# A change to a kernel

A Trainium2 kernel in raw Bass. Each change is traced through the code before it is run; then its result is given, and at the end why.

## The inputs

From the reference program:

~~~python
kernel_name = 'mk_perceiver_d2_seqx_r4_3cf217'
~~~

The reference program's inputs, by name, type and shape:

~~~text
x: float32 [128, 32, 256]
ctx_1024: float32 [128, 257, 256]
mask_BxSxS2_ik1: int32 [128, 32, 257]
L0_xattn_Wq: float32 [256, 256]
L0_xattn_bq: float32 [256]
L0_xattn_Wk: float32 [256, 256]
L0_xattn_bk: float32 [256]
L0_xattn_Wv: float32 [256, 256]
L0_xattn_bv: float32 [256]
L0_xattn_Wo: float32 [256, 256]
L0_xattn_bo: float32 [256]
L0_attn_W_in: float32 [512, 256]
L0_attn_conv_w: float32 [256, 3]
L0_attn_W_x: float32 [96, 256]
L0_attn_W_dt: float32 [256, 64]
L0_attn_b_dt: float32 [256]
L0_attn_A_log: float32 [256, 16]
L0_attn_D_param: float32 [256]
L0_attn_W_C: float32 [256, 16]
L0_attn_W_out: float32 [256, 256]
L0_ffn_w1: float32 [1024, 256]
L0_ffn_b1: float32 [1024]
L0_ffn_w2: float32 [256, 1024]
L0_ffn_b2: float32 [256]
L1_xattn_Wq: float32 [256, 256]
L1_xattn_Wk: float32 [256, 256]
L1_xattn_Wv: float32 [256, 256]
L1_xattn_Wo: float32 [256, 256]
L1_attn_w_qkv: float32 [256, 768]
L1_attn_w_proj: float32 [256, 256]
L1_attn_b_proj: float32 [256]
L1_ffn_switch_w: float32 [256, 8]
L1_ffn_switch_b: float32 [8]
L1_ffn_w1: float32 [8, 256, 1024]
L1_ffn_b1: float32 [8, 1024]
L1_ffn_w2: float32 [8, 1024, 256]
L1_ffn_b2: float32 [8, 256]
~~~

## The kernel

This version passes the check below. Parts that the changes do not touch are left out, as marked.

~~~python
from contextlib import ExitStack
import numpy as np
import concourse.bass as bass
from concourse import mybir
F32 = mybir.dt.float32
F16 = mybir.dt.float16
F8 = mybir.dt.float8e4
BF16 = mybir.dt.bfloat16
I32 = mybir.dt.int32
U32 = mybir.dt.uint32
ALU = mybir.AluOpType
ACT = mybir.ActivationFunctionType
AX = mybir.AxisListType
P = 128
D = 256
NB, T, S2 = 128, 32, 257
TOK = NB * T
# ... lines 18 to 25 left out
def wait(eng, sem, value):
    if isinstance(value, int) and value <= 0:
        return
    eng.wait_ge(sem, value)
# ... lines 30 to 55 left out
    def sem(self, name):
        sem = self.ctx.enter_context(self.nc.semaphore(f"{self.name}_{name}"))
        self.numbers.append(sem.num)
        return sem
# ... lines 60 to 120 left out
class LayerNorm:
    def __init__(self, sp, xres, norm):
        self.xres, self.norm, self.done = xres, norm, sp.sem("xn_done")
    def __call__(self, dve, g, out):
        at = bass.ds(g, 1)
        dve.tensor_scalar(out, self.xres[:, bass.ds(g * D, D)], self.norm["mean"][:, at], self.norm["rstd"][:, at],
                          ALU.subtract, ALU.mult).then_inc(self.done, 1)
def masked_attention(nc, d, xres, con, norm):
    RG, LAST = 2, S2 - 1
    SC = 0.25 / (WS * WS)
    NK, NV, NP, NW = 4, 4, 3, 3
    with ExitStack() as ctx:
        sp = Space(nc, ctx, "x0")
        sb, ps, sem = sp.sb, sp.ps, sp.sem
        pre = "L0_xattn_"
        W = {k: (sb(f"w{k}h", [P, C, D], F16), sb(f"w{k}l", [P, C, D], F16)) for k in "qkvo"}
        begin_layer(nc, "x0w", xres, norm, [(d[pre + "W" + k], *W[k], WS) for k in "qkvo"])
        def parts(name, shape, turns):
            return [(sb(f"{name}h{n}", shape, F16), sb(f"{name}l{n}", shape, F16)) for n in range(turns)]
# ... lines 140 to 159 left out
        pT = [sb(f"pT{n}", [P, 2, 512], F32) for n in range(NW)]
# ... lines 161 to 187 left out
        SLOTS = range(NB + 2 * GB)
# ... lines 189 to 201 left out
        def _(sync):
# ... lines 203 to 208 left out
            def load(g):
                wait(sync, ctx_split, (g - 1) * GB)
                sync.dma_start(ctx32[g % 2][:], d["ctxT"][g][:, :, :, 0:LAST]).then_inc(ctx_in[g % 2], 16)
# ... lines 212 to 216 left out
            load(0)
            load_mask(0)
            load(1)
            for g in range(1, NT):
                if g + 1 < NT:
                    load(g + 1)
                load_mask(g)
        @block.gpsimd
        def _(pool):
# ... lines 226 to 276 left out
            for b in SLOTS:
# ... lines 278 to 288 left out
        def _(pe):
# ... lines 290 to 296 left out
            def last_keys():
                pe.wait_ge(last_lo, 1)
                for h in range(C):
                    last = products(psK[:, h * NB:(h + 1) * NB],
                                    [part(W["k"], lambda w: w[:, cc, h * P:(h + 1) * P]) for cc in range(C)],
                                    [part(lastp, lambda x: x[:, cc, :]) for cc in range(C)])
                last.then_inc(kx_mm, 1)
                for h in range(C):
                    last = products(psV[:, h * NB:(h + 1) * NB],
                                    [part(W["v"], lambda w: w[:, cc, h * P:(h + 1) * P]) for cc in range(C)],
                                    [part(lastp, lambda x: x[:, cc, :]) for cc in range(C)])
# ... lines 308 to 315 left out
            def queries(g):
                pe.wait_ge(xn_lo, g + 1)
                for h in range(C):
                    last = products(psA[:, h * P:(h + 1) * P],
                                    [part(W["q"], lambda w: w[:, c, h * P:(h + 1) * P]) for c in range(C)],
# ... lines 321 to 342 left out
            def output(g):
                pe.wait_ge(ob_lo, g + 1)
                wait(pe, last_done, min(g + 3, NT))
                products(psA, [part(obp, lambda o: o[:, c, :]) for c in range(C)],
                         [part(W["o"], lambda w: w[:, c, :]) for c in range(C)]).then_inc(wo_mm, 1)
            def keys(b):
# ... lines 349 to 352 left out
                for h in range(C):
                    last = products(psK[:, h * LAST:(h + 1) * LAST],
                                    [part(W["k"], lambda w: w[:, cc, h * P:(h + 1) * P]) for cc in range(C)],
                                    [part(ctxp[b // GB % 2], lambda x: x[:, b % GB, cc, :]) for cc in range(C)])
                last.then_inc(k_mm, 1)
            def values(b):
# ... lines 359 to 361 left out
                for kt in range(2):
                    last = products(psV[:, kt * D:(kt + 1) * D],
                                    [part(ctxp[b // GB % 2], lambda x: x[:, b % GB, cc, kt * P:(kt + 1) * P]) for cc in range(C)],
                                    [part(W["v"], lambda w: w[:, cc, :]) for cc in range(C)])
# ... lines 366 to 390 left out
            def attend(b):
# ... lines 392 to 396 left out
                for kt in range(2):
                    for c in range(C):
                        to = (c * 2 + b % 2) * P
                        for r in range(RG):
                            s = r * C + c
                            last = pe.matmul(psO[64 * r:64 * r + 64, to:to + P],
                                             V[b % NV][:, kt, c * P + 64 * r:c * P + 64 * r + 64],
                                             pT[b % NW][:, kt, s * P:(s + 1) * P],
# ... lines 405 to 412 left out
            for b in SLOTS:
# ... lines 414 to 430 left out
        def _(act):
# ... lines 432 to 460 left out
            def take_pT(b):
                act.wait_ge(t_mm, b + 1)
                wait(act, pv_mm, b - NW + 1)
                act.activation(pT[b % NW][:, 0, :], psT[:, 0:512], ACT.Copy).then_inc(pt_first, 1)
# ... lines 465 to 496 left out
            for b in SLOTS:
# ... lines 498 to 511 left out
        def _(dve):
# ... lines 513 to 539 left out
            def take_pT(b):
                dve.wait_ge(t_mm, b + 1)
                wait(dve, pv_mm, b - NW + 1)
                dve.tensor_copy(pT[b % NW][:, 1, :], psT[:, 512:1024]).then_inc(pt_second, 1)
# ... lines 544 to 605 left out
            for b in SLOTS:
# ... lines 607 to 627 left out
def sigmoid_attention(nc, d, xres, con, norm):
    RG, LAST = 2, S2 - 1
    SC = 0.25 / (WS * WS)
    with ExitStack() as ctx:
        sp = Space(nc, ctx, "x1")
        sb, ps, sem = sp.sb, sp.ps, sp.sem
        pre = "L1_xattn_"
        W = {k: (sb(f"w{k}h", [P, C, D], F16), sb(f"w{k}l", [P, C, D], F16)) for k in "qkvo"}
        begin_layer(nc, "x1w", xres, norm, [(d[pre + "W" + k], *W[k], WS) for k in "qkvo"])
        def parts(name, shape, turns):
            return [(sb(f"{name}h{n}", shape, F16), sb(f"{name}l{n}", shape, F16)) for n in range(turns)]
# ... lines 639 to 644 left out
        vxr = [sb(f"vxr{n}", [64, GB, D], F16) for n in range(2)]
        vxm = [sb(f"vxm{n}", [64, GB, D], F16) for n in range(2)]
        own_head, head_sum = sb("own_head", [64, D], F16), sb("head_sum", [P, C, 64], F32)
# ... lines 648 to 654 left out
        px3 = [sb(f"px3_{n}", [64, P], F16) for n in range(2)]
        oT = [sb(f"oT{n}", [P, C, GB, T], F32) for n in range(2)]
        (obp,) = parts("ob", [P, C, P], 1)
        vx_dram = nc.dram_tensor("x1_vx", (2, NB, D), F16, kind="Internal").ap()
# ... lines 659 to 677 left out
        def run(eng, body):
            for i in range(LASTI + 1):
                body(i)
        def exists(i, c, off):
            return not isinstance(i, int) or 0 <= i * 8 + c + off < NB
# ... lines 683 to 693 left out
        def _(sync):
# ... lines 695 to 697 left out
            def load(i, gp):
                g = i * 2 + gp
                wait_apart(sync, ctx_split, (g - 1) * GB, sync_passed)
                sync.dma_start(ctx32[gp][:], d["ctxT"][bass.ds(g, 1)].rearrange("a p j c s -> (a p) j c s")[:, :, :, 0:LAST])\
                    .then_inc(ctx_in[gp], 16)
            def load_vx(i, gp):
                g = i * 2 + gp
                wait_apart(sync, vxm_ready, g - 1, sync_passed)
                for r in range(4):
                    src = vx_dram[r % 2:r % 2 + 1, bass.ds(g * GB, GB), :].to_broadcast([16, GB, D])
                    sync.dma_start(vxr[gp][16 * r:16 * r + 16], src).then_inc(vxr_in[gp], 16)
            load(0, 0)
            load(0, 1)
# ... lines 711 to 714 left out
            def body(i):
                for gp in range(2):
                    if not (isinstance(i, int) and i == 0):
                        load(i, gp)
                    load_vx(i, gp)
            run(sync, body)
        @block.gpsimd
        def _(pool):
# ... lines 723 to 756 left out
            def body(i):
                for c in range(8):
                    j = c % 4
                    if not exists(i, c - j, 4):
                        continue
                    after = (i + c // 4, 1 - c // 4)
                    split(*after, j)
                    if j == 2:
                        spread(*after)
                    if j == 3:
                        own_rows(*after)
            run(pool, body)
        @block.tensor
        def _(pe):
# ... lines 771 to 777 left out
            def last_keys():
                pe.wait_ge(last_lo, 1)
                for h in range(C):
                    last = products(psK[:, h * NB:(h + 1) * NB],
                                    [part(W["k"], lambda w: w[:, cc, h * P:(h + 1) * P]) for cc in range(C)],
                                    [part(lastp, lambda x: x[:, cc, :]) for cc in range(C)])
                last.then_inc(kx_mm, 1)
                products(psV[:, 0:D], [part(lastp, lambda x: x[:, cc, :]) for cc in range(C)],
                         [part(W["v"], lambda w: w[:, cc, :]) for cc in range(C)]).then_inc(vx_mm, 1)
# ... lines 787 to 794 left out
            def queries(i, gp):
                g = i * 2 + gp
                pe.wait_ge(xn_lo, g + 1)
                for h in range(C):
                    last = products(psA[:, h * P:(h + 1) * P],
                                    [part(W["q"], lambda w: w[:, c, h * P:(h + 1) * P]) for c in range(C)],
# ... lines 801 to 809 left out
            def output(i, gp):
# ... lines 811 to 816 left out
                products(psA, [part(obp, lambda o: o[:, c, :]) for c in range(C)],
                         [part(W["o"], lambda w: w[:, c, :]) for c in range(C)]).then_inc(wo_mm, 1)
# ... lines 819 to 824 left out
            def keys(i, c):
# ... lines 826 to 830 left out
                for h in range(C):
                    last = products(psK[:, h * LAST:(h + 1) * LAST],
                                    [part(W["k"], lambda w: w[:, cc, h * P:(h + 1) * P]) for cc in range(C)],
                                    [part(ctxp[gp], lambda x: x[:, j, cc, :]) for cc in range(C)])
                last.then_inc(k_mm, 1)
            def values(i, c):
# ... lines 837 to 840 left out
                for kt in range(2):
                    last = products(psV[:, kt * D:(kt + 1) * D],
                                    [part(ctxp[gp], lambda x: x[:, j, cc, kt * P:(kt + 1) * P]) for cc in range(C)],
                                    [part(W["v"], lambda w: w[:, cc, :]) for cc in range(C)])
# ... lines 845 to 894 left out
            def body(i):
                for c in range(8):
                    scores(i, c)
                    if exists(i, c, 2):
                        keys(*at(i, c, 2))
                    turn(i, c)
                    if exists(i, c, -2):
                        attend(*at(i, c, -2))
                    if exists(i, c, 1):
                        values(*at(i, c, 1))
            run(pe, body)
# ... lines 906 to 909 left out
        def _(act):
# ... lines 911 to 969 left out
            def body(i):
                for c in range(8):
                    j, ahead = c % 4, (i + c // 4, 1 - c // 4)
                    if c % 2 == 0 and exists(i, c, -4):
                        extract(*at(i, c, -4))
                    hi_v(i, c)
                    probs(i, c)
                    hi_pT(i, c)
                    if j == 2 and exists(i, c, -6):
                        hi_ob(i - (1 - c // 4), 1 - c // 4)
                    if exists(i, c, 2):
                        hi_k(*at(i, c, 2))
                    if j < 3 and exists(i, c - j, 4):
                        (hi_xn, hi_q, last_probs)[j](*ahead)
            run(act, body)
# ... lines 985 to 988 left out
        def _(dve):
# ... lines 990 to 997 left out
            def lo_q(i, gp):
# ... lines 999 to 1002 left out
                for c in range(C):
                    last = dve.tensor_tensor(
                        qx[:, c, :].rearrange("p (j q) -> p j q", q=T),
                        psA[:, c * P:(c + 1) * P].rearrange("p (j q) -> p j q", q=T),
                        kx[:, c, bass.ds(g * GB, GB)].unsqueeze(2).to_broadcast([P, GB, T]), ALU.mult)
# ... lines 1008 to 1045 left out
            def residual(i, gp):
                g = i * 2 + gp
                dve.wait_ge(wo_mm, g + 1)
                row = xres[:, bass.ds(g * D, D)]
# ... lines 1050 to 1062 left out
            def body(i):
                for c in range(8):
                    j, ahead = c % 4, (i + c // 4, 1 - c // 4)
                    if c % 2 == 0 and exists(i, c, -4):
                        extract(*at(i, c, -4))
                    lo_v(i, c)
                    lo_pT(i, c)
                    if j == 2 and exists(i, c, -6):
                        lo_ob(i - (1 - c // 4), 1 - c // 4)
                    if exists(i, c, 2):
                        lo_k(*at(i, c, 2))
                    if j < 3 and exists(i, c - j, 4):
                        (lo_xn, lo_q, lo_px)[j](*ahead)
                    if j == 3 and exists(i, c, -7):
                        residual(i - (1 - c // 4), 1 - c // 4)
                    if j == 3 and exists(i, c, 5):
                        ln(i + 1, c // 4)
            run(dve, body)
# ... lines 1081 to 1084 left out
def quantized_ffn(nc, d, xres, con, norm):
    SPAN, HC = 4, 8
    NI = NT // 8
    with ExitStack() as ctx:
        sp = Space(nc, ctx, "f0")
        sb, ps, sem = sp.sb, sp.ps, sp.sem
        W1 = (sb("w1h", [P, C, 1024], F16), sb("w1l", [P, C, 1024], F16))
        begin_layer(nc, "f0w", xres, norm, [(d["L0_ffn_w1"], *W1, WS)])
        w2, w2q = sb("w2", [P, HC, D], F32), sb("w2q", [P, HC, D], F8)
        b1 = sb("b1", [P, HC], F32)
        b2, b2q = sb("b2", [P, D], F32), sb("b2q", [P, D], F16)
        xn = sb("xn", [P, D], F32)
        xnp = [(sb(f"xnh{n}", [P, C, SPAN * P], F16), sb(f"xnl{n}", [P, C, SPAN * P], F16)) for n in range(2)]
        hid = [sb(f"hid{n}", [P, HC, SPAN * P], F8) for n in range(2)]
        y16 = [sb(f"y16_{n}", [P, D], F16) for n in range(2)]
# ... lines 1100 to 1106 left out
        h_mm, h_done, y_mm, y_done, x_done = sem("h_mm"), sem("h_done"), sem("y_mm"), sem("y_done"), sem("x_done")
        block = ctx.enter_context(nc.Block())
        LASTI = NI - 1
        def run(eng, body):
            for i in range(LASTI + 1):
                body(i)
# ... lines 1113 to 1117 left out
        def _(sync):
            sync.dma_start(w2[:], d["L0_ffn_w2"].rearrange("(k p) o -> p k o", p=P)).then_inc(const_in, 16)
            sync.dma_start(b1[:], d["L0_ffn_b1"]).then_inc(const_in, 16)
            sync.dma_start(b2[:], d["L0_ffn_b2"].rearrange("(a n) -> a n", a=1).to_broadcast([P, D])).then_inc(const_in, 16)
        @block.tensor
        def _(pe):
# ... lines 1124 to 1130 left out
            def hidden(i, c, k):
                gp = c // SPAN
                pe.wait_ge(xn_lo, i * 8 + (gp + 1) * SPAN)
                done = i * 16 + (gp * HC + k)
                wait(pe, h_done, done - 3)
                prods = [p for cc in range(C) for p in split_products(
                    (W1[0][:, cc, k * P:(k + 1) * P], W1[1][:, cc, k * P:(k + 1) * P]),
                    (xnp[gp][0][:, cc, :], xnp[gp][1][:, cc, :]))]
                for m, (a, b) in enumerate(prods):
                    last = pe.matmul(psH[k % 4][:], a, b, start=m == 0, stop=m == len(prods) - 1)
                last.then_inc(h_mm, 1)
# ... lines 1142 to 1153 left out
            def body(i):
                for c in range(8):
                    if ahead(i, c):
                        xnT(i, c + SPAN)
                    for k in (2 * (c % SPAN), 2 * (c % SPAN) + 1):
                        hidden(i, c, k)
                    if behind(i, c):
                        out(i, c)
            run(pe, body)
# ... lines 1163 to 1165 left out
        def _(act):
            act.wait_ge(const_in, 48)
            def hi_xn(i, c):
                n, gp, t = i * 8 + c, (c // SPAN) % 2, c % SPAN
                act.wait_ge(xnT_mm, n + 1)
                wait(act, h_mm, (i * 2 + c // SPAN - 1) * HC)
                act.activation(xnp[gp][0][:, :, t * P:(t + 1) * P], psX[:, 0:D].rearrange("p (c t) -> p c t", c=C),
                               ACT.Copy).then_inc(xn_hi, 1)
            def relu(i, c, k):
                gp = c // SPAN
                done = i * 16 + (gp * HC + k)
                wait_apart(act, h_mm, done + 1, act_passed)
                if k == 0:
                    wait_apart(act, y_mm, (i * 2 + gp - 1) * SPAN, act_passed)
                act.activation(hid[gp][:, k, :], psH[k % 4][:], ACT.Relu, bias=b1[:, k:k + 1], scale=1.0 / WS,
# ... lines 1181 to 1183 left out
            def body(i):
                for c in range(8):
                    if ahead(i, c):
                        hi_xn(i, c + SPAN)
                    for k in (2 * (c % SPAN), 2 * (c % SPAN) + 1):
                        relu(i, c, k)
            run(act, body)
        @block.vector
        def _(dve):
            dve.wait_ge(const_in, 48)
            dve.tensor_copy(w2q[:], w2[:], saturate=False).then_inc(wq_ready, 1)
            dve.tensor_copy(b2q[:], b2[:]).then_inc(wq_ready, 1)
# ... lines 1196 to 1204 left out
            def residual(i, c):
# ... lines 1206 to 1210 left out
                row = xres[:, bass.ds(n * D, D)]
# ... lines 1212 to 1217 left out
            def body(i):
                for c in range(8):
                    if ahead(i, c):
                        lo_xn(i, c + SPAN)
                    if ahead(i, c + 1):
                        ln(i, c + SPAN + 1)
                    if behind(i, c):
                        residual(i, c)
            run(dve, body)
            for c in range(8, 8 + SPAN):
                residual(LASTI, c)
def begin_state_space(nc, d, xres, norm, Wt, Wz, Wx, Wdt, Wc, Wout):
    pre = "L0_attn_"
    with ExitStack() as ctx:
# ... lines 1232 to 1253 left out
        def _(act):
            for n, (src, to, load, tap) in enumerate(parts):
                if load is not None:
                    act.wait_ge(landed[load], 16)
# ... lines 1258 to 1275 left out
def state_space(nc, d, xres, con, norm):
    NS, R, SLOTS = 16, 64, 8
# ... lines 1278 to 1280 left out
    with ExitStack() as ctx:
        sp = Space(nc, ctx, "m0")
        sb, ps, sem = sp.sb, sp.ps, sp.sem
        pre = "L0_attn_"
        def pair(name, shape):
            return sb(name + "h", shape, F16), sb(name + "l", shape, F16)
# ... lines 1287 to 1292 left out
        own_t = sb("own_t", [P, T], F16)
# ... lines 1294 to 1334 left out
        def _(pool):
# ... lines 1336 to 1347 left out
            def spread_b(n, t):
                if t == 0:
                    pool.wait_ge(pb_lo, n + 1)
                    wait(pool, drive_mm, SLOTS * (n - 2))
# ... lines 1352 to 1391 left out
        def _(pe):
# ... lines 1393 to 1452 left out
            def drive(n, s):
                h, jp, at = s // 4, s % 4, SLOTS * n + s
# ... lines 1455 to 1484 left out
            def ahead(n, s):
                real(drive, n + (s + 2) // SLOTS, (s + 2) % SLOTS)
# ... lines 1487 to 1511 left out
        def _(act):
# ... lines 1513 to 1549 left out
            def hi_uT(n):
                act.wait_ge(uT_mm, n + 1)
                wait(act, drive_mm, SLOTS * (n - 1))
# ... lines 1553 to 1583 left out
        def _(dve):
# ... lines 1585 to 1606 left out
            def scan(n, s):
                k, jp, at = 2 * n + s // 4, s % 4, SLOTS * n + s
# ... lines 1609 to 1643 left out
def self_attention(nc, d, xres, con, norm):
    ST, NST = 2 * P, NT // 2
    U, V4 = 4, H // 4
    SC = 0.25 / (WS * WS)
    with ExitStack() as ctx:
        sp = Space(nc, ctx, "a1")
        sb, ps, sem = sp.sb, sp.ps, sp.sem
        Wqkv = (sb("wqkvh", [P, C, 3 * D], F16), sb("wqkvl", [P, C, 3 * D], F16))
        Wp = (sb("wph", [P, C, D], F16), sb("wpl", [P, C, D], F16))
        begin_layer(nc, "a1w", xres, norm, [(d["L1_attn_w_qkv"], *Wqkv, WS), (d["L1_attn_w_proj"], *Wp, WS)])
        b_proj = sb("b_proj", [P, D], F32)
        def parts(name, shape, turns):
            return [(sb(f"{name}h{n}", shape, F16), sb(f"{name}l{n}", shape, F16)) for n in range(turns)]
# ... lines 1657 to 1681 left out
        def run(eng, body):
            for i in range(LASTI + 1):
                body(i)
        def exists(i, c, off, per=2):
            return not isinstance(i, int) or 0 <= per * U * i + c + off < per * NST
# ... lines 1687 to 1695 left out
        def _(pool):
# ... lines 1697 to 1715 left out
            def add_bias(i, c):
                g = i * 2 * U + c
                pool.wait_ge(norm_tile.done, g + 1)
                row = xres[:, bass.ds(g * D, D)]
# ... lines 1720 to 1727 left out
            def body(i):
                for c in range(2 * U):
                    after, front = steps(i, c)
                    lead, todo = (front, [(0, 0), (0, 1), (1, 0)]) if c % 2 else \
                        ((i + (c // 2 + 1) // U, (c // 2 + 1) % U), [None, (1, 1), None])
                    if not exists(i, c // 2, 2 if c % 2 else 1, 1) or isinstance(i, int) and i == 0 and c == 0:
                        todo = [None, None, None]
                    for m in range(3):
                        if m and exists(i, c, 1):
                            (sub, norm)[m - 1](*after)
                        if todo[m]:
                            spread(*lead, *todo[m])
                    add_bias(i, c)
            run(pool, body)
        @block.tensor
        def _(pe):
# ... lines 1744 to 1826 left out
            def body(i):
                for c in range(2 * U):
                    after, front = steps(i, c)
                    fe = exists(i, c // 2, 2, 1)
                    if exists(i, c, 1):
                        scores(*after)
                    transposes(i, c)
                    if exists(i, c, -1):
                        project(i, c)
                    if fe:
                        (xnT, keys)[c % 2](*front)
                    attend(i, c)
                    if fe:
                        (queries, values)[c % 2](*front)
            run(pe, body)
            project(LASTI, 2 * U)
        @block.scalar
        def _(act):
# ... lines 1845 to 1899 left out
            def body(i):
                for c in range(2 * U):
                    after, front = steps(i, c)
                    fe = exists(i, c // 2, 2, 1)
                    next_v = (i + (c // 2 + 1) // U, (c // 2 + 1) % U)
                    hi_pT(i, c)
                    if exists(i, c // 2, 1, 1):
                        set_out_v(*next_v, c % 2 * 2)
                    if fe:
                        (hi_xn, hi_k)[c % 2](*front)
                    if exists(i, c, 1):
                        exp(*after)
                    extract(i, c)
                    if exists(i, c // 2, 1, 1):
                        set_out_v(*next_v, c % 2 * 2 + 1)
                    hi_ob(i, c)
                    if fe:
                        (hi_q, hi_v)[c % 2](*front)
            run(act, body)
        @block.vector
        def _(dve):
# ... lines 1921 to 1962 left out
                g = i * 2 * U + c
                src = psO[:].rearrange("p (n h t) -> p n h t", h=4, t=T)
                for h in range(1, 4):
                    dve.wait_ge(o_part, g * 3 + h)
                    last = dve.scalar_tensor_tensor(o[:], src[:, :, h, :], con["mask4"][:, h:h + 1], o[:],
                                                    ALU.mult, ALU.add)
                    last.then_inc(o_part if h < 3 else o_ext, 1)
            def lo_ob(i, c):
                g = i * 2 * U + c
                dve.wait_ge(ob_hi, g + 1)
                dve.scalar_tensor_tensor(flat(obp[1][:]), flat(o[:]), 1.0 / PS, flat(obp[0][:]), ALU.mult, ALU.subtract)\
                    .then_inc(ob_lo, 1)
            def residual(i, c):
                g = i * 2 * U + (c - 1)
                dve.wait_ge(y_mm, g + 1)
                dve.wait_ge(b_added, g + 1)
                row = xres[:, bass.ds(g * D, D)]
                dve.scalar_tensor_tensor(row, psY[:, 0:D], 1.0 / (WS * WS), row, ALU.mult, ALU.add).then_inc(x_done, 1)
            for c in range(2):
                for f in (ln, lo_xn, lo_q, lo_k, lo_v):
                    f(0, c)
            ln(0, 2)
            add_max(0, 0)
            sum_recip(0, 0)
            def body(i):
                for c in range(2 * U):
                    after, front = steps(i, c)
                    fe = exists(i, c // 2, 2, 1)
                    if exists(i, c, 1):
                        add_max(*after)
                    lo_pT(i, c)
                    if exists(i, c, -1):
                        residual(i, c)
                    if fe:
                        (lo_xn, lo_k)[c % 2](*front)
                    if exists(i, c, 1):
                        sum_recip(*after)
                    if c % 2 == 0 and exists(i, c // 2, 3, 1):
                        ln(i + (c // 2 + 3) // U, (c // 2 + 3) % U)
                    extract(i, c)
                    lo_ob(i, c)
                    if fe:
                        (lo_q, lo_v)[c % 2](*front)
            run(dve, body)
            residual(LASTI, 2 * U)
def experts(nc, d, xres, con, norm, out):
    E, F = 8, 1024
    FC = F // P
    SLOTS = (TOK + E * (P - 1)) // P
    PIECE = C * F
    ROW = D + 4
    assert FC * D == PIECE and SLOTS == 39
    with ExitStack() as ctx:
        sp = Space(nc, ctx, "e1")
        sb = sp.sb
        W = (sb("wh", [P, 2 * E * PIECE], F16), sb("wl", [P, 2 * E * PIECE], F16))
        b1, b2 = sb("b1", [P, E * FC], F32), sb("b2", [P, E * D], F32)
# ... lines 2020 to 2026 stand in the diff
    NPIECE = 2 * E
    U, ROUNDS = 8, NPIECE // 4
    with ExitStack() as ctx:
        sp = Space(nc, ctx, "e1r")
        sb, ps, sem = sp.sb, sp.ps, sp.sem
        stage = [sb(f"stage{n}", [P, PIECE], F32) for n in range(2)]
        sw, s_bias = sb("sw", [P, C, E], F32), sb("s_bias", [P, E], F32)
        tri, ones, desc, slot, tokid = (sb(k, [P, n], t) for k, n, t in (
            ("tri", P, F32), ("ones", P, F32), ("desc", E, F32), ("slot", SLOTS, F32), ("tokid", NT + 1, I32)))
        consts = {"tri": tri, "ones": ones, "desc": desc, "slot": slot, "tokid": tokid}
        pad = sb("pad", [P, ROW], F32)
        xn_row = [sb(f"xn{n}", [P, ROW], F32) for n in range(2)]
        xn = [x[:, 0:D] for x in xn_row]
        meta = sb("meta", [P, NT, 4], F32)
        lg, ex, oh = sb("lg", [P, NT, E], F32), sb("ex", [P, NT, E], F32), sb("oh", [P, NT, E], F32)
        m1, m2 = sb("m1", [P, NT], F32), sb("m2", [P, NT], F32)
        tot, inc, go_on = sb("tot", [P, E, NT], F32), sb("inc", [P, E, NT], F32), sb("go_on", [P, E, NT], F32)
        cnt, cnt_i, till, off = sb("cnt", [P, E], F32), sb("cnt_i", [P, E], I32), sb("till", [P, E], F32), sb("off", [P, E], F32)
        cmp, own = sb("cmp", [P, SLOTS, E], F32), sb("own", [P, SLOTS], F32)
        place = sb("place", [P, NT], U32)
        row = [sb(f"row{n}", [P, ROW], F32) for n in range(U - 3)] + [*xn_row, pad]
        xnT = [row[n][:, 0:D] for n in range(2)]
        idx = [sb(f"idx{n}", [P, 1], U32) for n in range(U)]
        psX = [ps(f"psX{n}", [P, 512]) for n in range(2)]
        psL, psR = ps("psL", [P, 512]), ps("psR", [P, 512])
        const_in, pad_ready, pad_out = sem("const_in"), sem("pad_ready"), sem("pad_out")
        w_in = [sem(f"w_in{n}") for n in range(2)]
        w_hi, w_lo = sem("w_hi"), sem("w_lo")
        norm_tile = LayerNorm(sp, xres, norm)
        statistics = Statistics(sp)
        xnT_mm, xnT_done, l_mm = sem("xnT_mm"), sem("xnT_done"), sem("l_mm")
        step, e_done, oh_ready, r_mm = sem("step"), sem("e_done"), sem("oh_ready"), sem("r_mm")
        passed, pool_passed, x_copied, meta_copied = sem("passed"), sem("pool_passed"), sem("x_copied"), sem("meta_copied")
        placed = [sem(f"placed{n}") for n in range(U)]
        block = ctx.enter_context(nc.Block())
        LASTI = ROUNDS - 1
        def run(eng, body, first=0):
            for i in range(first, first + LASTI + 1):
                body(i)
        @block.sync
        def _(sync):
            sync.dma_start(sw[:], d["L1_ffn_switch_w"].rearrange("(c p) e -> p c e", p=P)).then_inc(const_in, 16)
            sync.dma_start(s_bias[:], d["L1_ffn_switch_b"].rearrange("(a n) -> a n", a=1).to_broadcast([P, E]))\
                .then_inc(const_in, 16)
            sync.dma_start(b1[:], d["L1_ffn_b1"]).then_inc(const_in, 16)
            sync.dma_start(b2[:], d["L1_ffn_b2"].rearrange("(a e) n -> a (e n)", a=1).to_broadcast([P, E * D]))\
                .then_inc(const_in, 16)
            for name, tile in consts.items():
                sync.dma_start(tile[:], d["rt_" + name]).then_inc(const_in, 16)
            def body(i):
                for c in range(2):
                    wait_apart(sync, w_lo, i * 2 + (c - 1), passed)
                    sync.dma_start(stage[c][:], d["L1_ffn_w"][bass.ds(i * 2 + c, 1)].rearrange("a p n -> (a p) n"))\
                        .then_inc(w_in[c], 16)
            run(sync, body)
            run(sync, body, ROUNDS)
        @block.tensor
        def _(pe):
# ... lines 2085 to 2092 left out
            def logits(i, c):
                t = i * U + c
                pe.wait_ge(xnT_done, t + 1)
                for k in range(C):
                    last = pe.matmul(psL[:, bass.ds(t * E, E)], xnT[c % 2][:, k * P:(k + 1) * P], sw[:, k, :],
                                     start=k == 0, stop=k == C - 1)
                last.then_inc(l_mm, 1)
            def body(i):
                for c in range(U):
                    if not (isinstance(i, int) and i * U + c + 1 >= NT):
                        transpose(i + (c + 1) // U, (c + 1) % U)
                    logits(i, c)
            transpose(0, 0)
            run(pe, body)
# ... lines 2107 to 2111 left out
        def _(act):
            def hi_w(i, c):
                act.wait_ge(w_in[c], i * 16 + 16)
                act.activation(W[0][:, bass.ds((i * 2 + c) * PIECE, PIECE)], stage[c][:], ACT.Copy, scale=WS).then_inc(w_hi, 1)
# ... lines 2116 to 2120 left out
            def body(i):
                for c in range(U):
                    if c % 4 == 0:
                        hi_w(i, c // 4)
                    take(i, c)
            run(act, body)
# ... lines 2127 to 2129 left out
            def copy_x(i, c):
                wait(act, placed[c], i * 16)
                act.activation(row[c][:, 0:D], xres[:, bass.ds((i * U + c) * D, D)], ACT.Copy).then_inc(x_copied, 1)
            def body(i):
                for c in range(U):
                    if c % 4 == 0:
                        hi_w(i + ROUNDS, c // 4)
                    copy_x(i, c)
            run(act, body)
        @block.vector
        def _(dve):
# ... lines 2141 to 2155 left out
            def lo_w(i, c):
                n = i * 2 + c
                dve.wait_ge(w_hi, n + 1)
                at = bass.ds(n * PIECE, PIECE)
                dve.scalar_tensor_tensor(W[1][:, at], stage[c][:], WS, W[0][:, at], ALU.mult, ALU.subtract).then_inc(w_lo, 1)
            def body(i):
                for c in range(U):
                    ln(i, c)
                    if c % 4 == 3:
                        lo_w(i, c // 4)
            run(dve, body)
# ... lines 2167 to 2183 left out
            did(dve.tensor_copy(meta[:, :, 0], m1[:]))
            did(dve.tensor_tensor(lg[:], ex[:], over_e(m1), ALU.is_ge))
            did(dve.tensor_tensor(lg[:], lg[:], desc[:].unsqueeze(1).to_broadcast([P, NT, E]), ALU.mult))
            did(dve.tensor_reduce(m2[:], lg[:], AX.X, ALU.max))
            did(dve.tensor_tensor(oh[:], lg[:], over_e(m2), ALU.is_equal))
            dve.sem_inc(oh_ready, 1)
            dve.wait_ge(r_mm, 1)
            did(dve.tensor_copy(tot[:], psR[:, NT * E:].rearrange("p (t e) -> p e t", e=E)))
            did(dve.tensor_tensor_scan(inc[:].rearrange("p e t -> p (e t)"), go_on[:].rearrange("p e t -> p (e t)"),
                                       tot[:].rearrange("p e t -> p (e t)"), 0.0, ALU.mult, ALU.add))
            did(dve.tensor_scalar(cnt[:], inc[:, :, NT - 1], float(P - 1), None, ALU.add))
            did(dve.tensor_copy(cnt_i[:], cnt[:]))
            did(dve.tensor_scalar(cnt_i[:], cnt_i[:], P.bit_length() - 1, None, ALU.logical_shift_right))
            did(dve.tensor_copy(cnt[:], cnt_i[:]))
            did(dve.tensor_tensor_scan(till[:], go_on[:, 0, 1:1 + E], cnt[:], 0.0, ALU.mult, ALU.add))
            did(dve.tensor_tensor(off[:], till[:], cnt[:], ALU.subtract))
            did(dve.tensor_scalar(off[:], off[:], float(P), None, ALU.mult))
            did(dve.tensor_tensor(inc[:], inc[:], tot[:], ALU.subtract))
            did(dve.tensor_tensor(inc[:], inc[:], off[:].unsqueeze(2).to_broadcast([P, E, NT]), ALU.add))
            did(dve.tensor_tensor(lg[:], inc[:].rearrange("p e t -> p t e"),
                                  psR[:, 0:NT * E].rearrange("p (t e) -> p t e", e=E), ALU.add))
            did(dve.tensor_tensor(lg[:], lg[:], oh[:], ALU.mult))
            did(dve.tensor_reduce(m2[:], lg[:], AX.X, ALU.add))
            did(dve.tensor_copy(place[:], m2[:]))
            did(dve.tensor_tensor(cmp[:], till[:].unsqueeze(1).to_broadcast([P, SLOTS, E]),
                                  slot[:].unsqueeze(2).to_broadcast([P, SLOTS, E]), ALU.is_le))
            did(dve.tensor_reduce(own[:], cmp[:], AX.X, ALU.add))
            did(dve.tensor_scalar(own[:], own[:], float(E - 1), None, ALU.min))
            did(dve.tensor_copy(owner[:], own[:]))
            dve.wait_ge(pad_out, 16)
            def copy_meta(i, c):
                t = i * U + c
                wait(dve, placed[c], i * 16)
                dve.tensor_copy(row[c][:, D:ROW], meta[:].rearrange("p t k -> p (t k)")[:, bass.ds(t * 4, 4)])\
                    .then_inc(meta_copied, 1)
                dve.tensor_copy(idx[c][:], place[:, bass.ds(t, 1)]).then_inc(meta_copied, 1)
            def body(i):
                for c in range(U):
                    copy_meta(i, c)
                    if c % 4 == 3:
                        lo_w(i + ROUNDS, c // 4)
            run(dve, body)
        @block.gpsimd
        def _(pool):
            pool.wait_ge(pad_ready, 2)
            pool.dma_start(rows_dram.rearrange("(s p) f -> p s f", p=P),
                           pad[:].unsqueeze(1).to_broadcast([P, SLOTS, ROW])).then_inc(pad_out, 16)
            pool.wait_ge(pad_out, 16)
            def put(i, c):
                t = i * U + c
                wait_apart(pool, x_copied, t + 1, pool_passed)
                wait_apart(pool, meta_copied, t * 2 + 2, pool_passed)
                pool.indirect_dma_start(rows_dram, bass.IndirectOffsetOnAxis(ap=idx[c][:], axis=0), row[c][:],
                                        None).then_inc(placed[c], 16)
            def body(i):
                for c in range(U):
                    put(i, c)
# ... lines 2241 to 2252 stand in the diff
        g = [sb(f"g{n}", [P, FC, P], F32) for n in range(2)]
        hid = [(sb(f"hidh{n}", [P, FC, P], F16), sb(f"hidl{n}", [P, FC, P], F16)) for n in range(2)]
        bias = [sb(f"bias{n}", [P, FC], F32) for n in range(2)]
        yb = sb("yb", [P, D], F32)
        o = [sb(f"o{n}", [P, D], F32) for n in range(4)]
        psX = ps("psX", [P, 512])
        psH = [ps(f"psH{n}", [P, 512]) for n in range(4)]
        psY = [ps(f"psY{n}", [P, 512]) for n in range(2)]
# ... lines 2261 to 2266 stand in the diff
        block = ctx.enter_context(nc.Block())
        LASTI = (SLOTS + U - 1) // U - 1
        def run(eng, body):
            for i in range(LASTI + 1):
                body(i)
        def exists(i, c, off):
            return not isinstance(i, int) or 0 <= i * U + c + off < SLOTS
        def at(i, c, off):
            return i + (c + off) // U, (c + off) % U
        def expert(eng, i, c):
            return eng.value_load(owner[0:1, bass.ds(i * U + c, 1)], min_val=0, max_val=7)
        @block.sync
        def _(sync):
            def load(i, c):
# ... lines 2281 to 2291 stand in the diff
                s = i * U + c
                pe.wait_ge(xn_done, s + 1)
                wait(pe, xn_lo, s)
# ... lines 2295 to 2309 stand in the diff
                    if k % 4 == 3:
                        last.then_inc(h_mm, 1)
# ... lines 2312 to 2322 stand in the diff
            def body(i):
                e = [expert(pe, *at(i, 0, -1)) if exists(i, 0, -1) else None]
                for c in range(U):
                    if exists(i, c, 1):
# ... lines 2327 to 2333 stand in the diff
        @block.scalar
        def _(act):
            def hi_xn(i, c):
                s = i * U + c
                act.wait_ge(xnT_mm, s + 1)
                wait(act, h_mm, (s - 1) * 2)
                act.activation(xnp[c % 2][0][:].rearrange("p c t -> p (c t)"), psX[:, 0:D], ACT.Copy).then_inc(xn_hi, 1)
            def take_bias(i, c):
                s = i * U + c
                e = expert(act, i, c)
                wait_apart(act, g_done, (s - 1) * FC, act_passed)
                act.activation(bias[c % 2][:], b1[:, bass.ds(e * FC, FC)], ACT.Copy).then_inc(bias_taken, 1)
            def gelu(i, c, k):
                s = i * U + c
                if k % 4 == 0:
                    act.wait_ge(h_mm, s * 2 + (k // 4 + 1))
                if k == 0:
                    act.wait_ge(bias_taken, s + 1)
                    wait(act, hid_lo, (s - 1) * 2)
                act.activation(g[c % 2][:, k, :], psH[c % 2 * 2 + k // 4][:, k % 4 * P:(k % 4 + 1) * P], ACT.Gelu_apprx_tanh, scale=1.0 / WS,
                               bias=bias[c % 2][:, k:k + 1]).then_inc(g_done, 1)
            hi_xn(0, 0)
            take_bias(0, 0)
            def body(i):
                for c in range(U):
                    if exists(i, c, 0):
                        for k in range(4):
                            gelu(i, c, k)
                        if exists(i, c, 1):
                            hi_xn(*at(i, c, 1))
                        for k in range(4, FC):
                            gelu(i, c, k)
                        if exists(i, c, 1):
                            take_bias(*at(i, c, 1))
            run(act, body)
        @block.gpsimd
        def _(pool):
            def hi_hid(i, c, half):
                s = i * U + c
                wait_apart(pool, g_done, s * FC + 4 * (half + 1), pool_passed)
                if half == 0:
                    wait_apart(pool, y_mm, s - 1, pool_passed)
                ks = slice(4 * half, 4 * half + 4)
                pool.tensor_scalar(hid[c % 2][0][:, ks, :], g[c % 2][:, ks, :], 1.0, 1.0, ALU.mult, ALU.mult).then_inc(hid_hi, 1)
            def scatter(i, c):
                s = i * U + c
                wait_apart(pool, o_done, s + 1, pool_passed)
                i1, c1 = at(i, c, -1)
                wait_apart(pool, put[c1], i1 * 16 + 16, pool_passed)
                pool.indirect_dma_start(out, bass.IndirectOffsetOnAxis(ap=row[c][:, ID:ID + 1].bitcast(U32), axis=0),
                                        o[c % 4][:], None).then_inc(put[c], 16)
            def body(i):
                for c in range(U):
                    if exists(i, c, 0):
                        hi_hid(i, c, 0)
                        hi_hid(i, c, 1)
                    if exists(i, c, -1):
                        scatter(*at(i, c, -1))
            run(pool, body)
            for c in range(U):
                pool.wait_ge(put[c], 16 * ((SLOTS - c + U - 1) // U))
        @block.vector
        def _(dve):
# ... lines 2397 to 2407 left out
            def lo_hid(i, c, half):
# ... lines 2409 to 2411 left out
                dve.tensor_tensor(hid[c % 2][1][:, ks, :], g[c % 2][:, ks, :], hid[c % 2][0][:, ks, :], ALU.subtract)\
                    .then_inc(hid_lo, 1)
            def finish(i, c):
                s = i * U + c
                e = expert(dve, i, c)
                wait_apart(dve, y_mm, s + 1, dve_passed)
                wait_apart(dve, o_done, s, dve_passed)
                dve.scalar_tensor_tensor(yb[:], psY[c % 2][:, 0:D], 1.0 / WS, b2[:, bass.ds(e * D, D)],
# ... lines 2420 to 2428 left out
            def body(i):
                for c in range(U):
                    if exists(i, c, 2):
                        normalise(*at(i, c, 2))
                    if exists(i, c, 1):
                        lo_xn(*at(i, c, 1))
                    if exists(i, c, 0):
                        lo_hid(i, c, 0)
                        lo_hid(i, c, 1)
                    if exists(i, c, -1):
                        finish(*at(i, c, -1))
            run(dve, body)
def program(nc, d, out, phases):
    with ExitStack() as ctx:
        sp = Space(nc, ctx, "all")
        xres = sp.sb("xres", [P, NT * D], F32)
        con = {"ident": sp.sb("ident", [P, P], F32),
               "mask4h": sp.sb("mask4h", [P, 4], F16), "row4": sp.sb("row4", [P, GB], F32), "phi": sp.sb("phi", [P, T], F32),
# ... lines 2447 to 2496 left out
def layouts(inputs):
# ... lines 2498 to 2516 left out
    w1, w2 = a.pop("L1_ffn_w1"), a.pop("L1_ffn_w2")
    E = w1.shape[0]
    w1, w2 = w1.reshape(E, C, P, -1), w2.reshape(E, -1, P, D)
    a["L1_ffn_w"] = np.stack([w.transpose(0, 2, 1, 3).reshape(E, P, -1) for w in (w1, w2)], 1).reshape(2 * E, P, -1)
# ... lines 2521 to 2534 left out
~~~

## The check

Each version is built for the chip and then run in the instruction-level simulator with its race detector on. The run must end, and the outputs must be finite and agree with the reference within bounds. A version can fail by a data race, a semaphore race, a deadlock, NaN or inf, wrong values, a read of memory that it has not written, or a refusal by the build. The simulator fills memory that was never written with NaN and refuses most reads of bytes that still belong to an earlier tile. The race detector takes semaphore waits and drains, with what follows from them, as order. Queue order serves between TensorE's matmuls and transposes, except in the row-tile case below; on another engine it does not order a compute instruction's write after an earlier compute instruction's read, whatever the distance. It also counts as data races, when nothing orders them, two engines on one PSUM bank and 32-partition quadrant, reads included; two matmuls from different row tiles of one tiling mode into one bank and quadrant; and two Pool instructions in which different Q7 cores both read or both write the same 16 partitions, the cores being counted from each operand's start partition. A wait on an engine's compute instruction covers its earlier compute instructions. Most reads of SBUF or PSUM bytes last written under another tensor's name are refused, padding included.

## Change 1, to the kernel above

~~~diff
--- before.py
+++ after.py
@@ -2020,7 +2020,7 @@
         owner = sb("owner", [P, SLOTS], I32)
         rows_dram = nc.dram_tensor("e1_rows", (SLOTS * P, ROW), F32, kind="Internal").ap()
         sort_tokens(nc, d, xres, con, norm, W, b1, b2, owner, rows_dram)
-        expert_tiles(nc, con, W, b1, b2, owner, rows_dram, out)
+        expert_tiles(nc, xres, con, W, b1, b2, owner, rows_dram, out)
 def sort_tokens(nc, d, xres, con, norm, W, b1, b2, owner, rows_dram):
     E, SLOTS, PIECE = 8, owner.shape[1], 2048
     ID, ROW = D + 1, D + 4
@@ -2241,12 +2241,14 @@
             run(pool, body)
             for c in range(U):
                 pool.wait_ge(placed[c], 16 * NT // U)
-def expert_tiles(nc, con, W, b1, b2, owner, rows_dram, out):
+def expert_tiles(nc, xres, con, W, b1, b2, owner, rows_dram, out):
     SLOTS, PIECE, FC, U = owner.shape[1], 2048, 8, 8
     PROB, ID, MEAN, RSTD, ROW = D, D + 1, D + 2, D + 3, D + 4
     with ExitStack() as ctx:
         sp = Space(nc, ctx, "e1t")
         sb, ps, sem = sp.sb, sp.ps, sp.sem
+        NW = 4
+        w1 = xres[:].bitcast(F16).rearrange("p (n k f) -> p n k f", n=NW, k=2)
         row = [sb(f"row{n}", [P, ROW], F32) for n in range(U)]
         xn = [sb(f"xn{n}", [P, D], F32) for n in range(2)]
         xnp = [(sb(f"xnh{n}", [P, C, P], F16), sb(f"xnl{n}", [P, C, P], F16)) for n in range(2)]
@@ -2261,6 +2263,7 @@
         row_in, put = [sem(f"row_in{n}") for n in range(U)], [sem(f"put{n}") for n in range(U)]
         xn_done, xnT_mm, xn_hi, xn_lo = sem("xn_done"), sem("xnT_mm"), sem("xn_hi"), sem("xn_lo")
         h_mm, g_done, hid_hi, hid_lo = sem("h_mm"), sem("g_done"), sem("hid_hi"), sem("hid_lo")
+        w1_in = [sem(f"w1_in{n}") for n in range(NW)]
         bias_taken, y_mm, y_taken, o_done = sem("bias_taken"), sem("y_mm"), sem("y_taken"), sem("o_done")
         passed, pool_passed, act_passed, pe_passed, dve_passed = (sem(k) for k in (
             "passed", "pool_passed", "act_passed", "pe_passed", "dve_passed"))
@@ -2281,11 +2284,18 @@
                 s = i * U + c
                 wait_apart(sync, put[c], i * 16, passed)
                 sync.dma_start(row[c][:], rows_dram[bass.ds(s * P, P)]).then_inc(row_in[c], 16)
-            def body(i):
-                for c in range(U):
-                    if exists(i, c, 0):
-                        load(i, c)
-            run(sync, body)
+            def take_weights(s):
+                e = expert(sync, s // U, s % U)
+                wait(sync, h_mm, 2 * (s - NW + 1))
+                for k in range(2):
+                    sync.dma_start(w1[:, s % NW, k, :], W[k][:, bass.ds(e * (2 * PIECE), PIECE)]).then_inc(w1_in[s % NW], 16)
+            for s in range(SLOTS):
+                take_weights(s)
+                if s == 0:
+                    for c in range(U):
+                        load(0, c)
+                if s + U < SLOTS:
+                    load((s + U) // U, (s + U) % U)
         @block.tensor
         def _(pe):
             def transpose(i, c):
@@ -2295,15 +2305,16 @@
                 for k in range(C):
                     last = pe.transpose(psX[:, k * P:(k + 1) * P], xn[c % 2][:, k * P:(k + 1) * P], con["ident"][:])
                 last.then_inc(xnT_mm, 1)
-            def hidden(i, c, e):
+            def hidden(i, c):
                 s = i * U + c
                 wait_apart(pe, xn_lo, s + 1, pe_passed)
+                pe.wait_ge(w1_in[s % NW], 32 * (s // NW + 1))
                 for k in range(FC):
                     half, bank = k // 4, psH[c % 2 * 2 + k // 4]
                     if k % 4 == 0:
                         wait(pe, g_done, (s - 2) * FC + 4 * (half + 1))
                     prods = [p for cc in range(C) for p in split_products(
-                        tuple(x[:, bass.ds(e * (2 * PIECE) + (cc * FC + k) * P, P)] for x in W),
+                        tuple(w1[:, s % NW, x, (cc * FC + k) * P:(cc * FC + k + 1) * P] for x in range(2)),
                         tuple(x[:, cc, :] for x in xnp[c % 2]))]
                     for m, (a, b) in enumerate(prods):
                         last = pe.matmul(bank[:, k % 4 * P:(k % 4 + 1) * P], a, b, start=m == 0, stop=m == len(prods) - 1)
@@ -2312,11 +2323,12 @@
             def outputs(i, c, e):
                 s = i * U + c
                 wait_apart(pe, y_taken, s - 1, pe_passed)
-                pe.wait_ge(hid_lo, s * 2 + 2)
                 prods = [p for k in range(FC) for p in split_products(
                     tuple(x[:, k, :] for x in hid[c % 2]),
                     tuple(x[:, bass.ds(e * (2 * PIECE) + (PIECE + k * D), D)] for x in W))]
                 for m, (a, b) in enumerate(prods):
+                    if m % (3 * FC // 2) == 0:
+                        pe.wait_ge(hid_lo, s * 2 + (m // (3 * FC // 2) + 1))
                     last = pe.matmul(psY[c % 2][:, 0:D], a, b, start=m == 0, stop=m == len(prods) - 1)
                 last.then_inc(y_mm, 1)
             transpose(0, 0)
@@ -2327,7 +2339,7 @@
                         transpose(*at(i, c, 1))
                     if exists(i, c, 0):
                         e.append(expert(pe, i, c))
-                        hidden(i, c, e[c + 1])
+                        hidden(i, c)
                     if exists(i, c, -1):
                         outputs(*at(i, c, -1), e[c])
             run(pe, body)
~~~

### Trace

1. Hunks in order.
- `experts`: passes `xres` to `expert_tiles`.
- `expert_tiles` head: `NW = 4`; `w1` is an F16 view of `xres`, shape [P, 4, 2, f].
- New semaphores `w1_in[0..3]`.
- Sync queue: new `take_weights(s)` (a `value_load` of `owner`, a wait on `h_mm`, two SBUF-to-SBUF DMAs from `W[k]` into `w1[:, s % NW, k, :]`); the `load` calls are reordered.
- `hidden`: waits on `w1_in[s % NW]`; the stationary operand comes from `w1` at a static offset.
- `outputs`: the `hid_lo` wait is split in two inside the product loop.
- `body`: `hidden(i, c)` without `e`.

2. Shape of `w1`. TOK = 4096, NT = 32, so `xres` is 8192 F32 = 16384 F16 per partition; f = 16384 / 8 = 2048 = PIECE. Each DMA moves [128, 2048] F16 to F16, with no cast, so the SP queue is legal. The largest read in `hidden` is (1·8 + 7)·128 + 128 = 2048, inside the slot. The source offset is at most 7·4096 + 2048, below 32768. Shapes and bounds agree, and no SBUF is added.

3. Is `xres` still needed? The last printed readers are `copy_x` and `ln` in `sort_tokens`. The old `expert_tiles` did not receive `xres`; rows come from `rows_dram` and the result goes to `out` by `scatter`. What follows `experts` in `program` is left out, and so is the code that joins blocks. `stage`/`row` space of the sort phase is freed and reused by this phase, and `owner`, written on DVE there, is read here by three engines without a wait, so the phase boundary already carries cross-engine order. `w1` is a view of the tensor `xres`, and the DMA writes each slot in full under that name before `hidden` reads it.

4. `w1_in` counts. Slot n gets two DMAs per use, 32 in total. s = 0 waits `w1_in[0] >= 32`, s = 4 waits 64, s = 38 waits `w1_in[2] >= 32·10 = 320`; slot 2 is used by s = 2, 6, …, 38, ten uses. Can a later use fill the count early? `take_weights(4)` waits `h_mm >= 2`, which comes after `hidden(0)` has passed its wait of 32. The Trainium skill, DMA: Bandwidth & Descriptors, warns that two DMAs in flight on one semaphore can fill each other's count; here the wait is for the sum of both, so only full landing meets it.

5. Overwrite of a slot. `hidden` increments `h_mm` at k = 3 and k = 7, so it is 2(s + 1) after `hidden(s)`. `take_weights(s)` waits 2(s − 3): s = 0..3 gives a value ≤ 0 and is skipped; s = 4 gives 2, the end of `hidden(0)`; s = 38 gives 70, the end of `hidden(34)`, the previous user of slot 2. The increment sits on the last matmul, and a wait on it covers earlier TensorE instructions. The write after read is ordered by that wait.

6. Split `hid_lo` wait. The body of `split_products` is left out; `3 * FC // 2 = 12` presumes three products per k, 24 in all, k-major by the comprehension. m = 0 waits 2s + 1 and covers k = 0..3; m = 12 waits 2s + 2 and covers k = 4..7. `lo_hid(i, c, 0)` then `lo_hid(i, c, 1)` give 2s + 1 and 2s + 2, and each reads `hid[..][0][:, ks, :]`, so the high half is done as well. With three products the halves match.

7. New order on the sync queue. The sequence is TW(0), load 0..7, load(8), TW(1), load(9), TW(2), load(10), TW(3), and so on. `load(8)` is `load(1, 0)` and contains `wait_apart(sync, put[0], 16, passed)`. `wait_apart` is left out, but its use is a wait for that value on the sync engine, which holds the instructions behind it. Question: does `put[0] >= 16` depend on TW(1), which stands behind `load(8)`?

8. The chain behind `put[0]`.
- `put[0]` reaches 16 only from `scatter(0, 0)`, which waits `o_done >= 1`.
- In the Pool `body`, `scatter` of s = 0 is issued at c = 1, after `hi_hid(0, 1, 0)` and `hi_hid(0, 1, 1)`; these wait `g_done >= 8 + 4 = 12` and 16.
- `g_done` above 8 needs `gelu(0, 1, 0)`, which waits `h_mm >= 3`.
- `h_mm = 3` comes from `hidden(0, 1)`, which now waits `w1_in[1] >= 32`.
- The first 32 on `w1_in[1]` come only from TW(1).
A second path gives the same result. `o_done >= 1` needs `finish(0)`, which waits `y_mm >= 1`. `y_mm` comes from `outputs` of s = 0, and the PE `body` issues that at c = 1 after `hidden(0, 1)`, so it stands behind the same `w1_in[1]` wait.

9. The cycle. Sync waits at `load(8)` for `put[0] >= 16`; `put[0]` needs `hidden(1)`; `hidden(1)` needs `w1_in[1] >= 32`; TW(1) is not issued until `load(8)` passes. In the old code nothing that TensorE needed stood behind `load(8)`, since rows 0..7 were already loaded. Now the loop closes on the first trip, on every schedule: `h_mm` stops at 2, `y_mm` at 0, `put[0]` at 0.

10. What runs before the stall. TW(0) does a `value_load` on the sync engine and a DMA with a register offset on an SBUF source. Whether the builder accepts this form, the Trainium skill does not say. Loads 0..7 wait `put[c] >= 0`. `transpose(0)`, `transpose(1)`, `hidden(0)`, the eight `gelu` calls of s = 0 and both `hi_hid`/`lo_hid` halves run under their old waits plus the wait of step 4. The DMAs read `W` and write only slot 0 of `xres`, which in this stretch only `hidden(0)` reads, behind its wait of 32 on `w1_in[0]`. No race arises in that stretch from the printed lines.

11. Weighing. Steps 2 to 6 close. Steps 7 to 9 give a circular wait among sync, TensorE, ScalarE and Pool that is certain at s = 0 to 1. A build refusal of the dynamic SBUF-source DMA, or a race report at the phase boundary, would come earlier, but neither is shown by the printed lines. The forecast is a deadlock: sync held at `put[0] >= 16`, TensorE held at `w1_in[1] >= 32`.

Verdict before the run: it deadlocks (chance of passing: 2 in 100).

### Result

The version deadlocked.

~~~text
DeadlockException: Deadlock detected!
simulate(): machine quiescent with 45 timeline(s) still parked — deadlock:
  core 0 I-49989: parked on SemWait { wait: SyncWait { sync_type: semaphore, id: 224, ant_name: Some("e1t_put0"), wait_mode: sem_ge_imm, wait_value: Some(16), wait_reg: None }, receive_overhead_ns: 0 }
  core 0 I-50890: parked on SemWait { wait: SyncWait { sync_type: semaphore, id: 248, ant_name: Some("e1t_w1_in1"), wait_mode: sem_ge_imm, wait_value: Some(32), wait_reg: None }, receive_overhead_ns: 29 }
~~~

## Trying a fix

Step 9 found this fault. `e1t_put0` at 16 is the sync queue's wait in `load(8)`; `e1t_w1_in1` at 32 is TensorE's in `hidden(0, 1)`. A repair must issue `take_weights(s + 1)` before `load(s + U)`; trailing by NW - 1 slots also keeps copies ahead.

~~~diff
--- before.py
+++ after.py
@@ -2295,6 +2295,7 @@
                     for c in range(U):
                         load(0, c)
-                if s + U < SLOTS:
-                    load((s + U) // U, (s + U) % U)
+                r = s - NW + 1 + U
+                if U <= r < SLOTS:
+                    load(r // U, r % U)
         @block.tensor
         def _(pe):
~~~

After `take_weights(s)` comes `load(s + 5)`, which waits for the scatter of s - 3. That scatter needs `hidden` only up to s - 2, whose weights are already issued. Rows 8 to 38 are loaded once each, and `normalise` needs row s + 5 only at slot s + 3. Counts and space stay as they were. The remaining risk is a race the stall hid, at slot reuse or in the left-out `wait_apart`; the `h_mm` wait should order the reuse. Chance of passing: 87 in 100.

The patched version passed the check.

The run confirms that the stall is gone and that the check finds no race behind it; the patched version was not run on a chip. It cures the fault. In queue order the row load behind `take_weights(s)` is now that of row s + 5 instead of s + 8, but each row r from 8 on still waits for the scatter of r - 8, as in the original kernel. The patch holds `take_weights(s + 1)`, once s is 3 or more and while rows remain to load, for the scatter of s - 3, later than its own `h_mm` wait asks. "A repair must issue" holds only for one shared queue, with the row buffers and the order on the other engines kept as they are; weight copies on another queue would also break the cycle.

## Why change 1 failed

A wait holds its queue, so nothing that the wait depends on may stand behind it; the rule comes from the code. The original kernel had the same `put` wait, but only later row loads stood behind it. A chip would hang too (not run): the Trainium skill, Debugging Trainium Hangs, names unsatisfiable semaphore waits as a cause of hangs.

The trace in hindsight. Step 7 asked the deciding question, and steps 8 and 9 closed the cycle; they hold. One sentence of step 9 says too much: in the old code rows 8 and later came from `load(8)` and the loads behind it, and TensorE needs them later; what holds is that none of them is needed for `put[0] >= 16`. The list in step 10 omits `transpose(2)`, which TensorE issues before `hidden(0, 1)`. Step 3 rested on the left-out block boundary, step 6 on the left-out `split_products`, step 7 on the left-out `wait_apart`; the message confirms the wait that step 7 assumed. The doubt in step 10 is settled: the build accepted the register-offset DMA from SBUF. The patched version keeps the `w1` view, the `w1_in` counts and the split `hid_lo` wait, so the check accepts them together, though no run tested each alone.

To carry over. When a new producer is interleaved with existing waits on one issuing queue, write out the queue's order for the first trips and check for each wait that nothing it depends on, through any engine, is issued behind it.
